# A change to a kernel

A Trainium2 kernel in raw Bass. Each change is traced through the code before it is run; then its result is given, and at the end why.

## The inputs

From the reference program:

~~~python
kernel_name = 'mk_adj_resnorm_d2_adj_r2_2f5a1f'
_drawn_inputs = setup_inputs
def setup_inputs(seed: int=0):
    np.random.seed(seed)
    _w = jnp.asarray
    def _rec_inputs():
        import jax
        import jax.numpy as jnp
        _gk = jax.random.key(seed)
        x = -9.806e-05 + 1 * jax.random.normal(jax.random.fold_in(_gk, 1), (4096, 64), jnp.float32)
        _a = jax.random.bernoulli(jax.random.fold_in(_gk, 2), 0.000488281, (4096, 4096))
        _a = jnp.logical_or(_a, jnp.swapaxes(_a, -1, -2))
        _a = jnp.logical_or(_a, jnp.eye(4096, dtype=bool))
        adj = _a.astype(jnp.int32)
        return (x, adj)
    x, adj = _rec_inputs()
    def _L0_gnn_setup():
        import jax, jax.numpy as jnp
        import numpy as np
        N = 4096
        D = 64
        NEG_INF = -9000000000000000.0
        LEAKY_SLOPE = 0.01
        key = jax.random.key(seed)
        k1, k2, k3 = jax.random.split(key, 3)
        h = jax.random.normal(k1, (N, D), dtype=jnp.float32)
        adj = jax.random.randint(k2, (N, N), 0, 2, dtype=jnp.int32)
        bound = float(np.sqrt(6.0 / (2 * D + 1)))
        a = jax.random.uniform(k3, (2 * D, 1), dtype=jnp.float32, minval=-bound, maxval=bound)
        return {'h': h, 'adj': adj, 'a': a}
    _L0_gnn_all = _L0_gnn_setup()
    _L0_gnn_in = {k: v for k, v in _L0_gnn_all.items() if k in ('a',)}
    del _L0_gnn_all
    def _L1_gnn_setup():
        import jax, jax.numpy as jnp
        import numpy as np
        ALPHA = 0.2
        NEG_INF = -9000000000000000.0
        key = jax.random.key(seed)
        k1, k2, k3, k4 = jax.random.split(key, 4)
        N, F_IN, F_OUT = (512, 64, 64)
        h = jax.random.normal(k1, (N, F_IN), dtype=jnp.float32)
        adj = jax.random.randint(k2, (N, N), 0, 2, dtype=jnp.int32)
        lim_W = 1.414 * np.sqrt(6.0 / (F_IN + F_OUT))
        W = jax.random.uniform(k3, (F_IN, F_OUT), minval=-lim_W, maxval=lim_W, dtype=jnp.float32)
        lim_a = 1.414 * np.sqrt(6.0 / (2 * F_OUT + 1))
        a = jax.random.uniform(k4, (2 * F_OUT, 1), minval=-lim_a, maxval=lim_a, dtype=jnp.float32)
        return {'h': h, 'adj': adj, 'W': W, 'a': a}
    _L1_gnn_all = _L1_gnn_setup()
    _L1_gnn_in = {k: v for k, v in _L1_gnn_all.items() if k in ('W', 'a')}
    del _L1_gnn_all
    return {'x': x, 'adj': adj, 'L0_gnn_a': _L0_gnn_in['a'], 'L1_gnn_W': _L1_gnn_in['W'], 'L1_gnn_a': _L1_gnn_in['a']}
def setup_inputs(seed=0):
    import zlib
    import numpy as np
    out = dict(_drawn_inputs(seed))
    spreads = {}
    factors = {}
    for name, (base, spread) in spreads.items():
        noise = np.random.default_rng([zlib.crc32(name.encode()), seed]).standard_normal(out[name].shape)
        drawn = base * np.exp(spread * noise) if base else spread * noise
        out[name] = jnp.asarray(drawn.astype(out[name].dtype))
    for name, factor in factors.items():
        out[name] = (out[name] * factor).astype(out[name].dtype)
    return out
~~~

## The kernel

This version passes the check below. Parts that the changes do not touch are left out, as marked.

~~~python
from contextlib import ExitStack
import concourse.bass as bass
from concourse import mybir
P = 128
N = 4096
F = 64
NQ = 8
TI = 4
KB = 8
NB = 4
ROWS = TI * P
KP = 2
NU = KB // KP
UW = KP * P
FD = F + 1
PD = F + 2
SPLIT = 3
WC = SPLIT * FD
SR = 4
MR = 2
SLOPE = (0.01, 0.2)
EPS = 1e-5
# ... lines 23 to 37 stand in the diff
ALU = mybir.AluOpType
ACT = mybir.ActivationFunctionType
# ... lines 40 to 42 left out
FP8 = mybir.dt.float8e4
E5M2 = mybir.dt.float8e5
I32 = mybir.dt.int32
U32 = mybir.dt.uint32
# ... lines 47 to 49 left out
def fast_attention(nc, x, adj, a0, w1, a1, x1_dram, out, flag, stored):
    with ExitStack() as ctx:
        def sb(name, shape, dt):
            return ctx.enter_context(nc.sbuf_tensor(name, shape, dt))
        def ps(name, shape, dt):
            return ctx.enter_context(nc.psum_tensor(name, shape, dt))
        def sem(name):
            return ctx.enter_context(nc.semaphore(name))
        mask_t = sb("mask_t", [P, NQ, NU, TI * P], U32)
        enc = sb("enc", [P, NU, TI, UW], F32)
        packs = sb("packs", [P, 2, TI, P], U32)
# ... lines 61 to 65 left out
        val = sb("val", [P, KB * NB, FD], F32)
        split = sb("split", [P, 2, NB, 2, 2, FD], F32)
# ... lines 68 to 74 left out
        ident = sb("ident", [P, P], F32)
# ... lines 76 to 84 left out
        bcol = sb("bcol", [P, 2, KB * NB], F32)
# ... lines 86 to 102 left out
        tb = ps("tb", [P, TI, P], F32)
        pg = ps("pg", [P, 512], F32)
        srcb = ps("srcb", [P, 2, 512], F32)
        x_landed = [sem(f"x_landed{i}") for i in range(XP)]
# ... lines 107 to 113 stand in the diff
        ident_zero = sem("ident_zero")
        ident_set = sem("ident_set")
# ... lines 116 to 123 left out
        d_mult = sem("d_mult")
        s_set = sem("s_set")
# ... lines 126 to 132 stand in the diff
        rows_turned = sem("rows_turned")
        xt_set = sem("xt_set")
# ... lines 135 to 147 left out
        w_prod = [sem(f"w_prod{i}") for i in range(2)]
        w_vec = sem("w_vec")
        w_act = sem("w_act")
        w_pool = sem("w_pool")
# ... lines 152 to 160 left out
        poss = sem("poss")
# ... lines 162 to 179 left out
        adj_v = adj.rearrange("(q p t) (u j) -> q u p t j", t=TI, p=P, u=NU)
        x_v = x.rearrange("(h q p t) d -> h p q (t d)", h=XP, t=TI, p=P)
# ... lines 182 to 196 stand in the diff
        pos32 = pos[:, :, :, :].rearrange("p r i b -> p r (i b)").bitcast(U32)
        neg8 = neg[:, :, :, :].bitcast(E5M2)
        pos8 = pos[:, :, :, :].bitcast(E5M2)
        part = scr[:, 0, :].rearrange("p (t s c) -> p t s c", t=TI, s=2)
        num = scr[:, 1, 0:TI * FD].rearrange("p (t c) -> p t c", t=TI)
        tmp = scr[:, 1, TI * FD:2 * TI * FD].rearrange("p (t c) -> p t c", t=TI)
# ... lines 203 to 207 left out
        def later(count):
            return not isinstance(count, int) or count > 0
# ... lines 210 to 212 left out
        def is_first(q):
            return isinstance(q, int) and q == 0
        def is_second(q):
            return isinstance(q, int) and q == 1
        def is_last_but_one(q):
            return isinstance(q, int) and q == NQ - 2
        def is_last(q):
            return isinstance(q, int) and q == NQ - 1
        def all_supertiles(eng, body):
            for layer in range(2):
                body(layer, 0)
                body(layer, 1)
                with eng.Fori(0, (NQ - 4) // 2) as i:
                    body(layer, 2 * i + 2)
# ... lines 227 to 260 stand in the diff
            if layer == 1 and is_first(q):
                eng.wait_ge(pdone[0], EPI[0] * NQ)
            elif later(q):
# ... lines 264 to 271 left out
            ops.tensor_tensor(num, num, tmp, ALU.add).then_inc(done, 1)
        def epilogue_empty_rows(eng, ops, layer, q, Q):
# ... lines 274 to 277 left out
            ops.tensor_scalar(zero_row, num[:, :, F], LEAST, None, ALU.is_lt).then_inc(done, 1)
            eng.wait_ge(done, base + 4)
            ops.tensor_tensor(den, num[:, :, F], zero_row, ALU.add).then_inc(done, 1)
            eng.wait_ge(mean_set, layer + 1)
            ops.tensor_tensor(tmpf, wide(zero_row, F), meanv[:, :].unsqueeze(1)
                                    .broadcast_to([P, TI, F]), ALU.mult).then_inc(done, 1)
            eng.wait_ge(done, base + 6)
            ops.tensor_tensor(numf, numf, tmpf, ALU.add).then_inc(done, 1)
        def epilogue_divide(eng, ops, layer, q, Q):
# ... lines 287 to 290 left out
            ops.tensor_tensor(numf, numf, wide(rden, F), ALU.mult).then_inc(done, 1)
            eng.wait_ge(done, base + 8)
            if layer == 1:
                apart(eng, q)
                ops.tensor_scalar(tmpf, numf, 0.0, None, ALU.min).then_inc(done, 1)
                eng.wait_ge(done, base + 9)
                apart(eng, q)
                ops.tensor_scalar(numf, numf, 0.0, None, ALU.max).then_inc(done, 1)
                eng.wait_ge(elu_exp, q + 1)
                apart(eng, q)
                ops.tensor_scalar(tmpf, tmpf, -1.0, None, ALU.add).then_inc(done, 1)
                eng.wait_ge(done, base + 11)
                ops.tensor_tensor(numf, numf, tmpf, ALU.add).then_inc(done, 1)
                eng.wait_ge(done, base + 12)
            if layer == 0:
                ops.tensor_tensor(numf, numf, val[:, TI * q:TI * q + TI, 0:F], ALU.add).then_inc(done, 1)
            else:
                eng.wait_ge(res_landed, 16 * (q + 1))
                ops.tensor_tensor(numf, numf, resid[:, :, :], ALU.add).then_inc(done, 1)
        def epilogue_norm(eng, ops, layer, q, Q):
# ... lines 311 to 318 left out
            ops.tensor_tensor(numf, numf, wide(mv[:, :, 0], F), ALU.subtract).then_inc(done, 1)
        def epilogue_end(eng, ops, layer, q, Q):
# ... lines 321 to 329 left out
            ops.tensor_tensor(xout[:, :, :], numf, wide(rstd, F), ALU.mult).then_inc(done, 1)
        block = ctx.enter_context(nc.Block())
# ... lines 332 to 357 left out
        def _(pool):
            nc.gpsimd.memset(ident[:, :], 0.0).then_inc(ident_zero, 1)
# ... lines 360 to 364 left out
            nc.gpsimd.affine_select(out=ident[:, :], in_=ident[:, :], compare_op=ALU.not_equal, fill=1.0,
                                    base=0, pattern=[[-1, P]], channel_multiplier=1).then_inc(ident_set, 1)
            nc.gpsimd.memset(val[:, :, F:FD], 1.0).then_inc(ones_col, 1)
# ... lines 368 to 382 stand in the diff
            for i in range(2):
                nc.gpsimd.tensor_copy(proj[i * F:(i + 1) * F, i, 0:F], wl1[i * F:(i + 1) * F, :]).then_inc(proj_low, 1)
# ... lines 385 to 387 left out
            nc.gpsimd.tensor_tensor(s_prod[:, TI:half], x_chunks[:, TI:half],
                                    att0[:, 0, :].unsqueeze(1).broadcast_to([P, half - TI, F]), ALU.mult)\
# ... lines 390 to 404 stand in the diff
                if layer == 0 and is_last(q):
                    groups = {3: (2,), 5: (3, 4, 5)}
                for k in range(KB):
                    for u in loads.get(k, ()):
                        load_adj(q + 1, u)
# ... lines 410 to 415 left out
            def change_layers():
                add_values(NQ - 2)
                pool.wait_ge(pdone[0], EPI[0] * NQ - 4)
                multiply(pool, nc.gpsimd, 1, 6)
                pool.wait_ge(pdone[0], EPI[0] * NQ - 3)
# ... lines 421 to 427 stand in the diff
                v = val[:, NB * g:NB * g + NB, 0:F]
                if g == 0:
# ... lines 430 to 435 left out
            for layer in range(2):
                for q in range(NQ):
                    if layer == 1 and is_first(q):
                        change_layers()
                    else:
# ... lines 441 to 447 stand in the diff
            nc.gpsimd.tensor_tensor(rstd, var, mhalf, ALU.pow).then_inc(rstd_end, 1)
        @block.scalar
        def _(act):
            for h in range(XP):
                act.dma_start(x_chunks[:, h * piece:(h + 1) * piece].rearrange("p (k b) d -> p k (b d)", b=NB), x_v[h])\
# ... lines 453 to 455 left out
            nc.scalar.copy(val[:, 0:half, 0:F], x_chunks[:, 0:half]).then_inc(val_set, 1)
            act.wait_ge(x_landed[2], 16)
            act.wait_ge(x_landed[3], 16)
            nc.scalar.copy(val[:, half:, 0:F], x_chunks[:, half:]).then_inc(val_set, 1)
            act.wait_ge(wt_turned, 1)
            nc.scalar.copy(wt[:, :], tb[0:F, 0, :]).then_inc(wt_copied, 1)
            def exps_of_d(layer, c0, c1, n):
                act.wait_ge(dcen_set, n + 1)
# ... lines 464 to 484 stand in the diff
                    act.wait_ge(projected, g)
                apart(act, g)
                nc.scalar.copy(xt[:, :, :], pg[:, 0:TI * F].rearrange("p (h i) -> p h i", i=P)).then_inc(xt_set, 1)
            def group_values(g):
# ... lines 489 to 493 left out
                nc.scalar.copy(vv[:, g, :, 0:F], v[:, :, 0:F]).then_inc(grp_set, 1)
                nc.scalar.copy(dd[:, g, :], v[:, :, F]).then_inc(grp_set, 1)
                nc.scalar.copy(scol[:, 1, g, :], v[:, :, F + 1]).then_inc(grp_set, 1)
# ... lines 497 to 499 left out
            def compare(layer, q, k):
                Q = NQ * layer + q
# ... lines 502 to 516 stand in the diff
            def body(layer, q):
                done = before(layer, q)
                for k in range(KB):
                    if layer == 1 and is_first(q) and k == KB - 1:
# ... lines 521 to 534 stand in the diff
                    if layer == 0 and is_second(q) and k == 0:
                        keep_parts(0, KB - 1)
                    if layer == 0 and is_second(q) and k == KB - 1:
                        exps_of_s(0, 2, NQ)
# ... lines 539 to 551 stand in the diff
                        if k == 0:
# ... lines 553 to 558 stand in the diff
                        exps_of_s(1, 0, NQ)
                    if layer == 0 and done is not None and k == 0 and not is_second(q):
# ... lines 561 to 575 left out
        @block.vector
        def _(dve):
            def look(n):
                dve.wait_ge(masked, n + 2)
# ... lines 580 to 608 stand in the diff
                                        WORD, None, ALU.bitwise_and).then_inc(masked, 1)
            def extract_first_lower():
# ... lines 611 to 617 stand in the diff
            def find_max(layer, chunks):
# ... lines 619 to 629 left out
            def clip_s(layer, q0, q1):
                flat, cs = scol[:, layer, q0:q1, :].rearrange("p q t -> p (q t)"), slice(TI * q0, TI * q1)
# ... lines 632 to 641 left out
            def set_scur(Q, layer, q):
# ... lines 643 to 654 stand in the diff
                nc.vector.tensor_tensor(w[:, :, :, 2, :], rest, top[:, :, :, 1, :], ALU.subtract)\
# ... lines 656 to 673 stand in the diff
                if layer == 1 and is_first(q):
                    dve.wait_ge(pdone[0], EPI[0] * (NQ - 1) + 2)
                elif later(q):
# ... lines 677 to 701 left out
            def judge():
                dve.wait_ge(looked, NU * NQ + 1)
# ... lines 704 to 727 left out
            def sum_d(h):
                dve.wait_ge(d_mult, h + 1)
                cs = slice(h * piece, (h + 1) * piece)
                nc.vector.tensor_reduce(dcol[:, 0, cs], d_prod[:, cs], AX.X, ALU.add).then_inc(d_set, 1)
            dve.wait_ge(x_landed[0], 16)
            times(0, piece, 1, d_prod).then_inc(d_mult, 1)
# ... lines 734 to 739 left out
            for h in range(1, XP):
                dve.wait_ge(x_landed[h], 16)
                times(h * piece, (h + 1) * piece, 1, d_prod).then_inc(d_mult, 1)
                sum_d(h)
            dve.wait_ge(d_set, XP)
# ... lines 745 to 747 left out
            for i in range(2):
                nc.vector.tensor_copy(proj[i * F:(i + 1) * F, i, F:PD], tb[i * F:(i + 1) * F, 1, 0:2])\
                    .then_inc(proj_set, 1)
# ... lines 751 to 757 stand in the diff
                done = before(1, 0)
                for k in range(KB):
                    if k == 7:
                        multiply(dve, nc.vector, 1, 7)
                        weigh(1, 7)
# ... lines 763 to 786 left out
            def body(layer, q):
# ... lines 788 to 792 left out
                for k in range(KB):
# ... lines 794 to 799 left out
                    positive(layer, q, k)
# ... lines 801 to 813 stand in the diff
                        if k % KP == 0:
                            pack(*next_pair(q, k // KP))
                        else:
                            extract(*next_pair(q, k // KP))
                    if done is not None and k == 0:
                        sum_parts(*done, range(TI // 2, TI))
                    if layer == 0 and is_first(q) and KP <= k < KB - 1:
                        weigh(0, k + 1)
                    if done is not None and done[0] == 0:
                        if k == 2:
# ... lines 824 to 835 stand in the diff
                            set_flag()
                    if layer == 1 and is_second(q) and k == 1:
                        take_mean(1)
                    if layer == 1 and is_second(q) and k == 3:
# ... lines 840 to 845 left out
                    if layer == 0 and is_second(q):
# ... lines 847 to 853 left out
                        if k == 4:
                            times(half, NQ * TI, 0, s_prod).then_inc(s_first, 1)
# ... lines 856 to 864 left out
                    if layer == 0 and is_last(q):
                        if k == 1:
                            dve.wait_ge(grp_set, 3 * (EARLY + 1))
# ... lines 868 to 870 left out
                    if layer == 0 and is_last_but_one(q):
                        if k == 0:
                            dve.wait_ge(grp_set, 3 * EARLY)
# ... lines 874 to 881 left out
            def finish():
# ... lines 883 to 895 left out
                def add_sides(t):
                    dve.wait_ge(side_scaled, t + 1)
                    nc.vector.scalar_tensor_tensor(num[:, t, :], part[:, t, 1, :], acol[:, 1, 1, q, t:t + 1],
                                                   num[:, t, :], ALU.mult, ALU.add).then_inc(tile_added, 1)
# ... lines 900 to 915 left out
                nc.vector.tensor_tensor(numf, numf, wide(rden, F), ALU.mult).then_inc(rows_end, 1)
# ... lines 917 to 924 left out
                for t in range(TI):
                    ins = nc.vector.bn_stats(bst[:, t, :], num[:, t, 0:F])
                ins.then_inc(rows_end, 1)
                dve.wait_ge(rows_end, 6)
                for t in range(TI):
                    ins = nc.vector.bn_aggr(mv[:, t, :], bst[:, t, :])
                ins.then_inc(rows_end, 1)
# ... lines 932 to 937 left out
                nc.vector.tensor_tensor(xout[:, :, :], numf, wide(rstd, F), ALU.mult).then_inc(out_end, 1)
            all_supertiles(dve, body)
# ... lines 940 to 954 stand in the diff
                    pe.wait_ge(signs, KB * (Q - 1))
                elif Q == 1:
                    pe.wait_ge(cmax_set, 1)
                for t in range(TI):
                    ins = nc.tensor.transpose(srcb[:, bank, t * P:(t + 1) * P], scur[:, t:t + 1].broadcast_to([P, P]),
                                              ident[:, :])
                ins.then_inc(spread, 1)
            def turn_stat(layer):
                pe.wait_ge(stat_set, layer + 1)
                nc.tensor.transpose(stat_bank(layer)[0:1, 0:P], stat[:, 0:1], ident[:, :]).then_inc(stat_turned, 1)
# ... lines 965 to 968 left out
            def turn_group(g):
# ... lines 970 to 977 left out
                for h in range(TI // 2):
                    ins = nc.tensor.transpose(pg[:, h * P:(h + 1) * P],
                                              xout[:, 2 * h:2 * h + 2, :].rearrange("p t d -> p (t d)"), ident[:, :])
                ins.then_inc(rows_turned, 1)
            def project_group(g):
                pe.wait_ge(xt_set, g + 1)
                for h in range(TI // 2):
                    ins = nc.tensor.matmul(pg[:, 2 * h * PD:2 * (h + 1) * PD], xt[:, h, :],
                                           proj[:, :, :].rearrange("p t c -> p (t c)"), start=True, stop=True)
                ins.then_inc(projected, 1)
            def products(layer, q, k, between):
                Q = NQ * layer + q
                u = KB * Q + k
                pe.wait_ge(poss, u + 1)
                apart(pe, q)
                if is_first(q):
                    pe.wait_ge(w_vec, WEIGH * (NQ * layer + k + 1))
                    if layer == 1 and k == KB - 1:
                        pe.wait_ge(w_pool, 1)
                    else:
                        pe.wait_ge(w_act, NQ * layer + k + 1)
                for t in range(TI):
                    if t == TI // 2:
                        between()
                    if k == 0 and later(Q):
# ... lines 1003 to 1009 stand in the diff
                            ins = nc.tensor.matmul(
                                acc[t][:, side * WC:(side + 1) * WC], m[:, t * P:(t + 1) * P, b],
                                wmov[:, layer, c, side * WC:(side + 1) * WC], start=first, stop=last, skip_group_check=True)
                    if k == KB - 1 and t < TI - 1:
                        ins.then_inc(acc_ready, 1)
# ... lines 1015 to 1021 stand in the diff
                            acc[t][:, side * WC:(side + 1) * WC], m[:, t * P:(t + 1) * P, b],
                            wmov[:, 1, c, side * WC:(side + 1) * WC], start=False, stop=last, skip_group_check=True)
                return ins
            def last_two_steps():
                u = KB * (2 * NQ - 1) + KB - 2
                pe.wait_ge(poss, u + 1)
                for t in range(TI // 2):
                    one_tile(t, KB - 2)
                pe.wait_ge(poss, u + 2)
# ... lines 1031 to 1036 left out
            def mean_pass(h):
                pe.wait_ge(x_landed[h], 16)
                ins = nc.tensor.matmul(pg[:, :], share[:, :].broadcast_to([P, P]), x_chunks[:, h * piece:(h + 1) * piece],
                                       start=h == 0, stop=h == XP - 1)
                if h == XP - 1:
                    ins.then_inc(mean_ps, 1)
# ... lines 1043 to 1046 left out
            nc.tensor.transpose(tb[0:F, 0, :], wl1[:, :], ident[:, :]).then_inc(wt_turned, 1)
            spread_rows(0, 0)
            pe.wait_ge(wt_copied, 1)
            nc.tensor.matmul(tb[:, 1, 0:2], wt[:, :], att1[:, :], start=True, stop=True).then_inc(wa_ready, 1)
            turn_stat(0)
# ... lines 1052 to 1058 stand in the diff
                done = before(layer, q)
                for k in range(KB):
# ... lines 1061 to 1067 stand in the diff
                            turn_pair(*next_pair(q, k // KP))
                        if layer == 0 and is_first(q) and k in MEAN_STEPS:
                            mean_pass(XP - len(MEAN_STEPS) + MEAN_STEPS.index(k))
                        if layer == 1 and is_second(q) and k == 0:
# ... lines 1072 to 1083 left out
                    if layer == 0 and is_last_but_one(q) and k == 1:
                        pe.wait_ge(grp_set, 3 * EARLY)
# ... lines 1086 to 1088 left out
                    if layer == 1 and is_last(q) and k == 6:
                        pe.wait_ge(ok_set, 2)
                        nc.tensor.transpose(pg[0:1, P:2 * P], ok[:, 0:1], ident[:, :]).then_inc(ok_turned, 1)
# ... lines 1092 to 1102 left out
def general_attention(nc, x, adj, a0, w1, a1, out):
# ... lines 1104 to 1107 left out
    with ExitStack() as ctx:
        def sb(name, shape, dt):
            return ctx.enter_context(nc.sbuf_tensor(name, shape, dt))
        def sem(name):
            return ctx.enter_context(nc.semaphore(name))
# ... lines 1113 to 1116 left out
        ident = sb("g_ident", [P, P], F32)
# ... lines 1118 to 1138 left out
        spread_ps = ctx.enter_context(nc.psum_tensor("g_spread_ps", [P, TI, P], F32))
        turn_ps = ctx.enter_context(nc.psum_tensor("g_turn_ps", [P, 2, TI, P], F32))
        sum_ps = ctx.enter_context(nc.psum_tensor("g_sum_ps", [P, F], F32))
# ... lines 1142 to 1155 left out
        adj_landed = sem("g_adj_landed")
# ... lines 1157 to 1173 left out
        block = ctx.enter_context(nc.Block())
# ... lines 1175 to 1217 left out
        def _(pe):
            pe.wait_ge(constants, 2)
            pe.wait_ge(landed, 16 * 4)
            for layer in range(2):
# ... lines 1222 to 1231 left out
                for g in range(G):
                    if layer or g:
                        pe.wait_ge(d_row_set, G * layer + g)
                    for t in range(TI):
                        c = TI * g + t
                        ins = nc.tensor.matmul(spread_ps[:, t, :], d_col[:, c:c + 1].broadcast_to([P, P]), ident[:, :],
                                               start=True, stop=True)
                    ins.then_inc(d_spread, 1)
                with pe.Fori(0, R) as r:
# ... lines 1241 to 1243 left out
                    def turn(g):
# ... lines 1245 to 1247 left out
                        for t in range(TI):
                            c = TI * g + t
                            ins = nc.tensor.transpose(turn_ps[:, g % 2, t, :], e[:, c * P:(c + 1) * P], ident[:, :])
                        ins.then_inc(w_turned, 1)
                    turn(0)
                    for g in range(G):
# ... lines 1254 to 1257 left out
                        for t in range(TI):
                            c = TI * g + t
                            ins = nc.tensor.matmul(sum_ps[:, :], pt[:, g % 2, t, :], values(layer)[:, c, :],
# ... lines 1261 to 1385 left out
~~~

## The check

Each version is built for the chip and then run in the instruction-level simulator with its race detector on. The run must end, and the outputs must be finite and agree with the reference within bounds. A version can fail by a data race, a semaphore race, a deadlock, NaN or inf, wrong values, a read of memory that it has not written, or a refusal by the build. The simulator fills memory that was never written with NaN and refuses most reads of bytes that still belong to an earlier tile.

## Change 1, to the kernel above

~~~diff
--- before.py
+++ after.py
@@ -23,15 +23,16 @@
 BELOW, ABOVE = -40.0, 20.0
 LEAST = 1e-30
 WORD = 0xFFFFFFFF
-NOT_BINARY = 0xD8D8D8D8
-UPPER, LOWER, LOWERED = 0xE0E0E0E0, 0x1C1C1C1C, 3
+NOT_BINARY = 0xC3C3C3C3
+NARROW = 0xC4C4C4C4
 BIT = (0x20202020, 0x04040404)
 WEAKER = 2.0 ** 7
 EPI = (13, 17)
 EARLY = 5
-LOOKS = (4, 5, 6)
-LATE_LOOKS = (2, 4, 5, 6)
-LATE = 12
+LATE_LOOKS = (0, 2, 3, 4, 5, 6)
+FIRST_LOOKS = (5, 6)
+LOADS = {1: 0, 2: 1, 6: 2, 7: 3}
+ORDER = ((0, 2, 1, 3, 4, 6, 5, 7), (0, 1, 2, 3, 4, 5, 6, 7))
 WEIGH = 2
 XP = 4
 MEAN_STEPS = (2, 4)
@@ -107,7 +108,7 @@
         val_set = sem("val_set")
         a_landed = sem("a_landed")
         w_landed = sem("w_landed")
-        adj_first = sem("adj_first")
+        adj_first = [sem(f"adj_first{i}") for i in range(KP)]
         adj_landed = [sem(f"adj_landed{i}") for i in range(NU)]
         res_landed = sem("res_landed")
         ones_set = sem("ones_set")
@@ -126,7 +127,6 @@
         proj_low = sem("proj_low")
         d_set = sem("d_set")
         looked = sem("looked")
-        lowered = sem("lowered")
         packed = sem("packed")
         turned = sem("turned")
         masked = sem("masked")
@@ -182,15 +182,16 @@
         x1_v = x1_dram.rearrange("(q p t) d -> q p (t d)", t=TI, p=P)
         out_v = out.rearrange("(q p t) d -> q p (t d)", t=TI, p=P)
         half, piece = NQ * TI // 2, NQ * TI // XP
-        def parts_of(layer, g):
-            return split[:, g % 2]
-        def weights_of(layer, g):
+        def parts_of(i):
+            return split[:, i % 2]
+        def weights_of(layer, i):
+            g = block_at(layer, i)
             return wmov[:, layer, NB * g:NB * g + NB]
-        def top_of(layer, g):
-            return parts_of(layer, g).rearrange("p b s r c -> p (b s r c)").bitcast(BF16)\
+        def top_of(i):
+            return parts_of(i).rearrange("p b s r c -> p (b s r c)").bitcast(BF16)\
                 .rearrange("p (b s r c h) -> p b s r c h", b=NB, s=2, r=2, h=2)[:, :, :, :, :, 1]
         lone_mean = enc[:, 0, 0, :].rearrange("p (t d) -> p t d", d=F)
-        enc8 = enc[:, :, :, :].bitcast(FP8)
+        enc8 = [enc[:, u, :, :].bitcast(E5M2 if u % 2 else FP8) for u in range(NU)]
         encw = enc[:, :, :, :].bitcast(U32)
         mask_pairs = mask_t[:, :, :, :].rearrange("p q u i -> p (q u) i")
         neg32 = neg[:, :, :, :].rearrange("p r i b -> p r (i b)").bitcast(U32)
@@ -227,34 +228,44 @@
                     body(layer, 2 * i + 3)
                 body(layer, NQ - 2)
                 body(layer, NQ - 1)
-        def pieces(q, u):
-            return NU * q + u + 2
-        def next_pair(q, u):
-            return (q, u + 1) if u < NU - 1 else (q + 1, 0)
+        def pieces(q, m):
+            return NU * q + m + 2
+        def next_pair(q, m):
+            return (q, m + 1) if m < NU - 1 else (q + 1, 0)
+        def block_at(layer, k):
+            return ORDER[layer][k]
+        def mask_at(block):
+            u, half = block // KP, block % KP
+            return KP * (u // 2) + half, u % 2
+        def landed_of(m):
+            return KP * (m // KP), m % KP
+        def is_weak(g):
+            return mask_at(g)[1] == 1
         def b_lots(layer, g):
             if layer == 0:
-                return 2 if g == 0 else 3
-            return 6 if g < EARLY else {EARLY: 9, EARLY + 1: 11, EARLY + 2: 14}[g]
+                return 3 if is_weak(g) else 2
+            return 6 if g < EARLY else {EARLY: 8, EARLY + 1: 11, EARLY + 2: 14}[g]
         def s_lots(layer, q):
             return 6 if layer else 2 if q < 2 else 4
         def before(layer, q):
             if is_first(q):
                 return None if layer == 0 else (0, NQ - 1, NQ - 1)
             return layer, q - 1, NQ * layer + q - 1
-        def multiply(eng, ops, layer, g):
-            n = NQ * layer + g
+        def multiply(eng, ops, layer, i):
+            n = NQ * layer + i
+            g = block_at(layer, i)
             cs = slice(NB * g, NB * g + NB)
             if layer == 1:
                 eng.wait_ge(grp_set, 3 * (g + 1))
-            elif g:
-                eng.wait_ge(poss, max(g - 1, 1))
+            elif i:
+                eng.wait_ge(poss, max(i - 1, 1))
             eng.wait_ge(b_set, b_lots(layer, g))
             if n > 1:
                 eng.wait_ge(w_vec, WEIGH * (n - 1))
                 eng.wait_ge(w_act, n - 1)
-            ops.tensor_tensor(parts_of(layer, g)[:, :, :, 0, :], val[:, cs, :].unsqueeze(2).broadcast_to([P, NB, 2, FD]),
+            ops.tensor_tensor(parts_of(i)[:, :, :, 0, :], val[:, cs, :].unsqueeze(2).broadcast_to([P, NB, 2, FD]),
                               bcol[:, :, cs].rearrange("p s b -> p b s").unsqueeze(3).broadcast_to([P, NB, 2, FD]),
-                              ALU.mult).then_inc(w_prod[g % 2], 1)
+                              ALU.mult).then_inc(w_prod[i % 2], 1)
         def epilogue_sums(eng, ops, layer, q, Q):
             done, base = pdone[layer], EPI[layer] * q
             numf, tmpf = num[:, :, 0:F], tmp[:, :, 0:F]
@@ -368,15 +379,19 @@
             nc.gpsimd.memset(proj[:, :, :], 0.0).then_inc(proj_zero, 1)
             pool.wait_ge(ones_set, 3)
             def load_adj(q, u):
+                if is_second(q):
+                    pool.wait_ge(turned, KP)
                 if later(q):
-                    pool.wait_ge(packed, pieces(q - 1, u))
-                nc.gpsimd.dma_start(enc8[:, u, :, :], adj_v[q, u]).then_inc(adj_landed[u], 16)
+                    pool.wait_ge(packed, NU * (q - 1) + KP * (u // 2) + 1)
+                nc.gpsimd.dma_start(enc8[u], adj_v[q, u]).then_inc(adj_landed[u], 16)
             pool.wait_ge(x_landed[0], 16)
             cut = P * NB
-            nc.gpsimd.dma_start(enc8[:, 0, :, 0:cut], adj_v[0, 0][:, :, 0:cut]).then_inc(adj_first, 16)
-            nc.gpsimd.dma_start(enc8[:, 0, :, cut:], adj_v[0, 0][:, :, cut:]).then_inc(adj_landed[0], 16)
+            for u in range(KP):
+                nc.gpsimd.dma_start(enc8[u][:, :, 0:cut], adj_v[0, u][:, :, 0:cut]).then_inc(adj_first[u], 16)
             pool.wait_ge(x_landed[2], 16)
-            for u in range(1, NU):
+            for u in range(KP):
+                nc.gpsimd.dma_start(enc8[u][:, :, cut:], adj_v[0, u][:, :, cut:]).then_inc(adj_landed[u], 16)
+            for u in range(KP, NU):
                 load_adj(0, u)
             pool.wait_ge(w_landed, 16 * 4)
             pool.wait_ge(proj_zero, 1)
@@ -390,15 +405,15 @@
                 .then_inc(s_next, 1)
             pool.wait_ge(val_set, 2)
             pool.wait_ge(ones_col, 1)
-            for g in range(KB):
-                multiply(pool, nc.gpsimd, 0, g)
-                if g % KP == 1:
-                    load_adj(1, g // KP)
+            for i in range(KB):
+                multiply(pool, nc.gpsimd, 0, i)
+                if i in LOADS:
+                    load_adj(1, LOADS[i])
             def body(layer, q):
                 done = before(layer, q)
                 stages = {0: epilogue_sums, 1: epilogue_empty_rows, 2: epilogue_divide, 4: epilogue_norm,
                           5: epilogue_end}
-                loads = {0: (0,), 2: (1,), 4: (2,), 6: (3,)} if layer == 0 and not (is_first(q) or is_last(q)) else {}
+                loads = {0: (0,), 1: (1,), 4: (2,), 5: (3,)} if layer == 0 and not (is_first(q) or is_last(q)) else {}
                 groups = {}
                 if layer == 0 and is_last_but_one(q):
                     groups = {3: (0,), 5: (1,)}
@@ -421,7 +436,7 @@
                 nc.gpsimd.tensor_tensor(rstd, var, mhalf, ALU.pow).then_inc(pdone[0], 1)
                 w = weights_of(1, 7).rearrange("p b (s c) -> p b s c", s=2)[:, :, :, 0:2 * FD]
                 pool.wait_ge(w_vec, WEIGH * (NQ + 7) + 1)
-                nc.gpsimd.tensor_copy(w, top_of(1, 7).rearrange("p b s r c -> p b s (r c)")).then_inc(w_pool, 1)
+                nc.gpsimd.tensor_copy(w, top_of(7).rearrange("p b s r c -> p b s (r c)")).then_inc(w_pool, 1)
                 add_values(NQ - 1)
             def add_values(g):
                 pool.wait_ge(grp_set, 3 * g + 1)
@@ -441,7 +456,7 @@
                         body(layer, q)
             pool.wait_ge(mean_set, 2)
             pool.wait_ge(lone_set, 1)
-            pool.wait_ge(packed, pieces(NQ - 1, NU - 1))
+            pool.wait_ge(packed, NU * NQ - 1)
             nc.gpsimd.tensor_tensor(lone_mean, wide(lone[:, :], F), meanv[:, :].unsqueeze(1).broadcast_to([P, TI, F]),
                                     ALU.mult).then_inc(lone_mean_set, 1)
             pool.wait_ge(var_end, 1)
@@ -464,21 +479,22 @@
                 nc.scalar.activation(bcol[:, 0, c0:c1], dcen[:, c0:c1], ACT.Exp).then_inc(b_set, 1)
                 nc.scalar.activation(bcol[:, 1, c0:c1], dcen[:, c0:c1], ACT.Exp, scale=SLOPE[layer])\
                     .then_inc(b_set, 1)
-            def even_out(c0, c1, sets):
-                g0, g1 = c0 // NB, c1 // NB
-                weak = bcol[:, :, :].rearrange("p s (g b) -> p s g b", b=NB)[:, :, g0 + 1 - g0 % 2:g1:2, :]
+            def even_out(weak, sets):
                 act.wait_ge(b_set, sets)
                 nc.scalar.activation(weak, weak, ACT.Copy, scale=WEAKER).then_inc(b_set, 1)
+            both_weak = bcol[:, :, :].rearrange("p s (h r) -> p s h r", h=2)[:, :, :, KP * NB:2 * KP * NB]
+            def weak_groups(g0, g1):
+                return bcol[:, :, NB * g0:NB * g1]
             def exps_of_s(layer, q0, q1):
                 act.wait_ge(scen_set, s_lots(layer, q0))
                 for side, scale in ((0, 1 - SLOPE[layer]), (1, SLOPE[layer] - 1)):
                     nc.scalar.activation(acol[:, layer, side, q0:q1, :].rearrange("p q t -> p (q t)"),
                                          scen[:, side, TI * q0:TI * q1], ACT.Exp, scale=scale).then_inc(a_set, 1)
-            def keep_parts(layer, g):
-                n = NQ * layer + g
-                w = weights_of(layer, g).rearrange("p b (s c) -> p b s c", s=2)[:, :, :, 0:2 * FD]
+            def keep_parts(layer, i):
+                n = NQ * layer + i
+                w = weights_of(layer, i).rearrange("p b (s c) -> p b s c", s=2)[:, :, :, 0:2 * FD]
                 act.wait_ge(w_vec, WEIGH * n + 1)
-                nc.scalar.copy(w, top_of(layer, g).rearrange("p b s r c -> p b s (r c)")).then_inc(w_act, 1)
+                nc.scalar.copy(w, top_of(i).rearrange("p b s r c -> p b s (r c)")).then_inc(w_act, 1)
             def copy_turned(g):
                 act.wait_ge(rows_turned, g + 1)
                 if later(g):
@@ -502,15 +518,14 @@
                 u = KB * Q + k
                 if k == 0:
                     act.wait_ge(spread, Q + 1)
-                    if layer == 0 and is_first(q):
-                        act.wait_ge(d_set, 1)
-                if layer == 0 and is_first(q) and k % KP == 0:
-                    act.wait_ge(d_set, k // KP + 1)
+                g = block_at(layer, k)
+                if layer == 0 and is_first(q):
+                    act.wait_ge(d_set, g // KP + 1)
                 if later(u - SR + 1):
                     act.wait_ge(mm_done, u - SR + 1)
                 apart(act, q)
                 for b in range(NB):
-                    c = NB * k + b
+                    c = NB * g + b
                     ins = nc.scalar.activation(neg[:, k % SR, :, b], srcb[:, q % 2, :], ACT.Sign,
                                                bias=dcol[:, layer, c:c + 1])
                 ins.then_inc(signs, 1)
@@ -521,14 +536,14 @@
                         copy_turned(NQ - 1)
                         group_values(NQ - 1)
                         exps_of_d(1, NB * (NQ - 1), NB * NQ, 4)
-                        even_out(NB * (NQ - 1), NB * NQ, 13)
+                        even_out(weak_groups(NQ - 1, NQ), 13)
                     compare(layer, q, k)
                     if layer == 0 and is_first(q):
                         if k == 0:
                             exps_of_d(0, 0, KB * NB, 0)
                         else:
                             if k == 1:
-                                even_out(0, KB * NB, 2)
+                                even_out(both_weak, 2)
                             keep_parts(0, k - 1)
                         if k == 6:
                             exps_of_s(0, 0, 2)
@@ -539,13 +554,12 @@
                     if layer == 0 and is_last_but_one(q):
                         if k == 3:
                             exps_of_d(1, 0, NB * EARLY, 1)
-                            even_out(0, NB * EARLY, 5)
+                            even_out(weak_groups(KP, 2 * KP), 5)
                         if k == 6:
                             keep_parts(1, 0)
                     if layer == 0 and is_last(q):
                         if k == 4:
                             exps_of_d(1, NB * EARLY, NB * (EARLY + 1), 2)
-                            even_out(NB * EARLY, NB * (EARLY + 1), 8)
                         if k == 6:
                             keep_parts(1, 2)
                     if layer == 1 and is_first(q):
@@ -553,6 +567,7 @@
                             group_values(NQ - 2)
                         if k == 2:
                             exps_of_d(1, NB * (NQ - 2), NB * (NQ - 1), 3)
+                            even_out(weak_groups(NQ - 2, NQ - 1), 10)
                         if k in (0, 1, 6):
                             keep_parts(1, {0: 4, 1: 5, 6: 6}[k])
                     if layer == 1 and is_second(q) and k == 1:
@@ -580,29 +595,21 @@
                 dve.wait_ge(looked, n + 1)
                 nc.vector.scalar_tensor_tensor(odd[:, :], mask_pairs[:, n, :], NOT_BINARY, odd[:, :],
                                                ALU.bitwise_and, ALU.bitwise_or).then_inc(looked, 1)
-            def lower(q, u, piece, made):
-                dve.wait_ge(adj_landed[u], 16 * (q + 1))
-                if later(piece - 1):
-                    dve.wait_ge(turned, piece - 1)
+            def pack(q, m):
+                u, half = landed_of(m)
+                for v in (u, u + 1):
+                    dve.wait_ge(adj_landed[v], 16 * (q + 1))
+                if later(NU * q + m - 1):
+                    dve.wait_ge(turned, NU * q + m)
                 apart(dve, q)
-                nc.vector.tensor_scalar(packs[:, (u + 1) % 2, :, :], encw[:, u, :, P:UW], LOWERED, LOWER,
-                                        ALU.logical_shift_right, ALU.bitwise_and)\
-                    .then_inc(made, 1)
-            def pack(q, u):
-                lower(q, u, pieces(q, u) - 1, lowered)
-                dve.wait_ge(lowered, NU * q + u)
-                nc.vector.scalar_tensor_tensor(packs[:, (u + 1) % 2, :, :], encw[:, u, :, 0:P], UPPER,
-                                               packs[:, (u + 1) % 2, :, :], ALU.bitwise_and, ALU.bitwise_or)\
+                nc.vector.scalar_tensor_tensor(packs[:, m % 2, :, :], encw[:, u + 1, :, half * P:(half + 1) * P], NARROW,
+                                               encw[:, u, :, half * P:(half + 1) * P], ALU.bitwise_and, ALU.bitwise_or)\
                     .then_inc(packed, 1)
-            def extract(q, u):
-                dve.wait_ge(turned, pieces(q, u))
+            def extract(q, m):
+                dve.wait_ge(turned, pieces(q, m))
                 apart(dve, q)
-                nc.vector.tensor_scalar(mask_t[:, q, u, :], tb[:, :, :].rearrange("p t i -> p (t i)").bitcast(U32),
+                nc.vector.tensor_scalar(mask_t[:, q, m, :], tb[:, :, :].rearrange("p t i -> p (t i)").bitcast(U32),
                                         WORD, None, ALU.bitwise_and).then_inc(masked, 1)
-            def pack_first_upper():
-                dve.wait_ge(adj_first, 16)
-                nc.vector.tensor_scalar(packs[:, 0, :, :], encw[:, 0, :, 0:P], UPPER, None, ALU.bitwise_and)\
-                    .then_inc(packed, 1)
             def extract_first_upper():
                 dve.wait_ge(turned, 1)
                 nc.vector.tensor_scalar(mask_t[:, 0, 0, :], tb[:, :, :].rearrange("p t i -> p (t i)").bitcast(U32),
@@ -611,7 +618,7 @@
                 dve.wait_ge(turned, 2)
                 dve.wait_ge(masked, 1)
                 nc.vector.scalar_tensor_tensor(mask_t[:, 0, 0, :],
-                                               tb[:, :, :].rearrange("p t i -> p (t i)").bitcast(U32), WORD,
+                                               tb[:, :, :].rearrange("p t i -> p (t i)").bitcast(U32), NARROW,
                                                mask_t[:, 0, 0, :], ALU.bitwise_and, ALU.bitwise_or).then_inc(masked, 1)
             def over_rows(a, tiles):
                 return a.unsqueeze(1).broadcast_to([P, tiles, F])
@@ -643,12 +650,12 @@
                 if later(Q):
                     dve.wait_ge(spread, Q)
                 nc.vector.tensor_copy(scur[:, :], scol[:, layer, q, :]).then_inc(scur_set, 1)
-            def weigh(layer, g):
-                n = NQ * layer + g
-                both, top = parts_of(layer, g), top_of(layer, g)
+            def weigh(layer, i):
+                n = NQ * layer + i
+                both, top = parts_of(i), top_of(i)
                 rest = both[:, :, :, 1, :]
-                w = weights_of(layer, g).rearrange("p b (s r c) -> p b s r c", s=2, r=SPLIT)
-                dve.wait_ge(w_prod[g % 2], n // 2 + 1)
+                w = weights_of(layer, i).rearrange("p b (s r c) -> p b s r c", s=2, r=SPLIT)
+                dve.wait_ge(w_prod[i % 2], n // 2 + 1)
                 nc.vector.tensor_tensor(rest, both[:, :, :, 0, :], top[:, :, :, 0, :], ALU.subtract)\
                     .then_inc(w_vec, 1)
                 dve.wait_ge(w_vec, WEIGH * n + 1)
@@ -656,18 +663,20 @@
                     .then_inc(w_vec, 1)
             def negative(layer, q, k):
                 u = KB * (NQ * layer + q) + k
+                m, bit = mask_at(block_at(layer, k))
                 dve.wait_ge(signs, u + 1)
                 if layer == 0:
-                    dve.wait_ge(masked, 1 if is_first(q) and k == 0 else pieces(q, k // KP))
-                nc.vector.scalar_tensor_tensor(neg32[:, k % SR, :], mask_t[:, q, k // KP, :], BIT[k % KP],
+                    dve.wait_ge(masked, 1 if is_first(q) and k == 0 else pieces(q, m))
+                nc.vector.scalar_tensor_tensor(neg32[:, k % SR, :], mask_t[:, q, m, :], BIT[bit],
                                                neg32[:, k % SR, :], ALU.bitwise_and, ALU.bitwise_and)\
                     .then_inc(negs, 1)
             def positive(layer, q, k):
                 u = KB * (NQ * layer + q) + k
+                m, bit = mask_at(block_at(layer, k))
                 if later(u - MR + 1):
                     dve.wait_ge(mm_done, u - MR + 1)
                 dve.wait_ge(negs, u + 1)
-                nc.vector.scalar_tensor_tensor(pos32[:, k % MR, :], mask_t[:, q, k // KP, :], BIT[k % KP],
+                nc.vector.scalar_tensor_tensor(pos32[:, k % MR, :], mask_t[:, q, m, :], BIT[bit],
                                                neg32[:, k % SR, :], ALU.bitwise_and, ALU.bitwise_xor)\
                     .then_inc(poss, 1)
             def sum_parts(layer, q, Q, tiles=range(TI)):
@@ -751,7 +760,6 @@
             spread_max(0)
             take_max(0)
             centre(0, 0, KB * NB)
-            pack_first_upper()
             extract_first_upper()
             weigh(0, 0)
             def change_layers():
@@ -801,13 +809,10 @@
                     if done is not None and k == 0:
                         sum_parts(*done, range(0, TI // 2))
                     if layer == 0 and is_first(q) and k < KP:
-                        if k == 0:
-                            lower(0, 0, 1, packed)
-                        else:
-                            pack(0, 1)
                         weigh(0, k + 1)
                         if k == 0:
                             extract_first_lower()
+                            pack(0, 1)
                         else:
                             extract(0, 1)
                     elif layer == 0 and not (is_last(q) and k >= KB - KP):
@@ -824,12 +829,11 @@
                             take_reciprocal(*done[0:2])
                         if k == 3:
                             take_stats(*done)
-                    if layer == 0 and not (is_first(q) or is_second(q) or is_last_but_one(q) or is_last(q)):
-                        if k in LOOKS:
-                            look(3 * q - 6 + LOOKS.index(k))
                     if layer == 1 and not is_first(q):
+                        if k in FIRST_LOOKS and is_second(q):
+                            look(FIRST_LOOKS.index(k))
                         if k in LATE_LOOKS and not (is_second(q) or is_last(q)):
-                            look(4 * q - 8 + (LATE + LATE_LOOKS.index(k)))
+                            look(6 * q - 12 + len(FIRST_LOOKS) + LATE_LOOKS.index(k))
                         if is_last(q) and k == 3:
                             judge()
                         if is_last(q) and k == KB - 1:
@@ -940,15 +944,18 @@
             finish()
         @block.tensor
         def _(pe):
-            def turn_masks(half, piece):
-                pe.wait_ge(packed, piece + 1)
+            def turn_words(words, piece):
                 if later(piece):
                     pe.wait_ge(masked, piece)
                 for t in range(TI):
-                    ins = nc.tensor.transpose(tb[:, t, :], packs[:, half, t, :].bitcast(F32), ident[:, :])
+                    ins = nc.tensor.transpose(tb[:, t, :], words[:, t, :], ident[:, :])
                 ins.then_inc(turned, 1)
-            def turn_pair(q, u):
-                turn_masks((u + 1) % 2, pieces(q, u) - 1)
+            def turn_first(i):
+                pe.wait_ge(adj_first[i], 16)
+                turn_words(enc[:, i, :, 0:P], i)
+            def turn_pair(q, m):
+                pe.wait_ge(packed, NU * q + m)
+                turn_words(packs[:, m % 2, :, :].bitcast(F32), pieces(q, m) - 1)
             def spread_rows(Q, bank):
                 pe.wait_ge(scur_set, Q + 1)
                 if later(Q - 1):
@@ -1003,7 +1010,7 @@
                         pe.wait_ge(acc_free, TI * (Q - 1) + t + 1)
                         apart(pe, q)
                     for b in range(NB):
-                        c = NB * k + b
+                        c = NB * block_at(layer, k) + b
                         for side, m in enumerate((pos8[:, k % MR], neg8[:, k % SR])):
                             first = k == 0 and b == 0 and side == 0
                             last = k == KB - 1 and b == NB - 1 and side == 1
@@ -1015,7 +1022,7 @@
                 ins.then_inc(mm_done, 1)
             def one_tile(t, k):
                 for b in range(NB):
-                    c = NB * k + b
+                    c = NB * block_at(1, k) + b
                     for side, m in enumerate((pos8[:, k % MR], neg8[:, k % SR])):
                         last = k == KB - 1 and b == NB - 1 and side == 1
                         ins = nc.tensor.matmul(
@@ -1052,7 +1059,7 @@
             spread_stat(0)
             pe.wait_ge(proj_set, 2)
             pe.wait_ge(proj_low, 2)
-            turn_masks(0, 0)
+            turn_first(0)
             mean_pass(1)
             def body(layer, q):
                 Q = NQ * layer + q
@@ -1061,7 +1068,7 @@
                     def between():
                         if layer == 0 and is_first(q) and k < KP:
                             if k == 0:
-                                turn_masks(1, 1)
+                                turn_first(1)
                             else:
                                 turn_pair(0, 1)
                         elif layer == 0 and k % KP == 0 and not (is_last(q) and k == KB - KP):
~~~

### Trace

1. The hunks in order.
 - Constants: `NOT_BINARY` 0xC3 bytes, new `NARROW` 0xC4 bytes, `LOADS`, `ORDER`; `LOOKS`, `LATE`, `UPPER`, `LOWER` leave.
 - Semaphores: `adj_first` becomes two, `lowered` goes.
 - `enc8` becomes a list, E5M2 for odd u and FP8 e4m3 for even u.
 - Helpers `block_at`, `mask_at`, `landed_of`, `is_weak`; `b_lots` and `multiply` re-indexed.
 - Pool: `load_adj` waits, split first loads, `LOADS`.
 - Act: `even_out` over weak groups, `compare` by block.
 - DVE: `pack`, `extract`, masks, `look` schedule. PE: `turn_first`, `turn_words`, `turn_pair`, `block_at` in products.

2. Encodings. Integer 1 cast to e4m3 (bias 7) is 0x38; to e5m2 (bias 15) it is 0x3C. `pack` computes (odd & 0xC4) | even: 0x3C & 0xC4 = 0x04, so the byte is 0x38 | 0x04 = 0x3C with both set, 0x38 with the even alone, 0x04 with the odd alone. `BIT` is (0x20, 0x04): 0x38 has 0x20 and lacks 0x04; 0x04 has the other. `NOT_BINARY` 0xC3 is clear of 0x3C. An even value of 2 is 0x40, caught by 0xC3; an odd 2 in e5m2 is 0x40, kept by 0xC4. The binary input decodes properly.

3. Does the PE transpose keep these bits as F32? A word has bytes from {0, 0x04, 0x38, 0x3C}; the exponent of 0x3C3C3C3C is ordinary, and a word with top byte 0 and next byte 0x38 has exponent bits 0 and is subnormal. The old packed bytes 0x20, 0x1C and the like gave subnormals too when the top byte was zero. No NaN pattern arises, since no byte reaches 0x7F. `turn_first` transposes raw `enc`, bytes 0x38 or 0x3C: finite. For the first piece mask = even | (turned odd & NARROW) in `extract_first_lower`, the same result as step 2.

4. Which block has which mask? Load u covers columns u*1024 onward; `UW`=256 words per tile row, KP=2 blocks per load. Block g: u=g//2, half=g%2, mask m = 2*(u//2)+half, bit u%2. Blocks 0,1,2,3 give (0,0),(1,0),(0,1),(1,1); blocks 4..7 give (2,0),(3,0),(2,1),(3,1). `pack(q,m)` takes `landed_of(m)` = (2*(m//2), m%2) and words half*128 on of u and u+1: matches. `turn_first(i)` turns `enc[:, i, :, 0:P]`, blocks 0 and 2, into m=0. Correct.

5. Is the scaling by `WEAKER` consistent? Bit 0x20 in E5M2 is exponent 8, 2^-7; 0x04 is exponent 1, 2^-14. The ratio is 2^7, so bit-1 groups need 2^7. `is_weak(g)` is g in 2,3,6,7. `both_weak` splits 32 columns into h=2 of 16 and takes r 8..16, groups 2,3,6,7. Layer 1: `weak_groups(2,4)` early, (6,7) at k==2, (7,8) at the end. All right.

6. `b_set` counts. Layer 0: two exps make 2, even_out 3. Layer 1: exps of EARLY 5, even_out waits 5, makes 6; group 5 exps makes 8; group 6 exps 10, even_out waits 10, makes 11; group 7 exps 13, even_out waits 13, makes 14. `b_lots` = 6, 8, 11, 14. Groups 0,1 in layer 0 read `bcol` with wait 2 while even_out writes groups 2,3,6,7: disjoint columns.

7. `ORDER[0]` = (0,2,1,3,4,6,5,7): position 1 is block 2, mask 0 bit 1, needing `masked` 2 = pieces(0,0). Position 2, block 1, mask 1, needs pieces(0,1)=3. For q=0: masked 1 is extract_first_upper, 2 extract_first_lower at k=0, 3 `extract(0,1)` at k=1. At DVE's k=1 the order is negative, positive, then extract; `negative` for k=1 wants masked 2, issued at k=0. If a look-ahead negative(k+1) sits in lines 794 to 799, k=1's negative would run before extract_first_lower; the old code had the same structure, with k=1 in old code reading mask piece (0,0) also needing pieces(0,0)=2. The need by position is unchanged: m for k is 0,0,1,1,2,2,3,3, equal to k//KP. `negative` and `positive` in layer 1 use natural order with masks complete.

8. `turned` and `packed` counts. turn_first(0), turn_first(1) make turned 1,2; pack(0,1) is packed 1. Then pack(q,m) gives packed NU*q+m; `turn_pair` waits that. Its turned index pieces = NU*q+m+2, `extract` waits it; `turn_words` waits masked >= pieces-1. pack(0,1) slot 1; pack(0,2) slot 0. pack's WAR wait: turned >= NU*q+m, the turn of pack m-2 has index NU*q+m-2+2. Matches. For m=1, q=0: `later(0)` false, no previous slot user. m=2: waits turned 2; slot 0 is fresh. Good.

9. Does pack(0,1) at k=0 deadlock? It needs `adj_landed[0]` and [1] at 16; those loads need x_landed only. PE turn_first(1) happens in `between` of k=0, needing masked 1 and adj_first[1]; extract_first_lower waits turned 2 and precedes pack(0,1) on DVE. PE products(0,0,0) needs poss 1, which was issued before; turn_first(1) follows. Then PE at k=1 turn_pair(0,1) waits packed 1: given. DVE's extract(0,1) at k=1 needs turned 3, from PE's k=1 between, which needs poss 2, w_vec for 2 weighs and w_act 2: weigh(0,1) was at k=0; keep_parts(0,1) on Act at k=2 after compare(0,2). That needs signs slots, SR=4. DVE weigh(0,2) precedes extract. Its multiply i=2 on Pool waits poss 1 and w_vec 2, w_act 1, b_lots(1)=2. Open.

10. `load_adj(1, LOADS[i])`. i=1: u=0, waits turned 2 (both raw PE reads done) and packed NU*0+0+1 = 1. Packed m=0 never happens; u=0,1 bytes are read by turn_first and pack(0,1). pack(0,1) at packed 1 covers half 1, and turned 2 covers half 0. Columns of half 0 beyond: P words = 128 words = 512 bytes, `cut`=512. OK. Does Pool deadlock at i=1? Pool must later supply multiply i=2; weigh(0,2) on DVE at k=1 waits it. turned 2 and packed 1 come from DVE k=0 (before weigh(0,2)): weigh(0,1) needs multiply i=1, already issued before the load. Fine. i=6: u=2, waits packed 3 = pack(0,3). next_pair packs at even k: k=2 packs (0,2), k=4 packs (0,3). Multiply i=7 is needed by weigh(0,7) at k=6, after k=4. Multiply 6 waits poss 5; fine.

11. For q≥1, load_adj(q+1,u): packed >= NU*q + 2*(u//2) + 1, so pack(q,1) for u 0,1 and pack(q,3) for u 2,3. `packed` of (q,m) is NU*q+m. Pack of (q,1) occurs at k=0 of q and (q,0) at k=6 of q-1, so both are before. The `is_second` wait holds only when q is an integer 1, right for q=1 only. Loads at 0,1,4,5 come after those packs. In q=1..6 the load for q+1 is done; pack(q+1,0) at k=6 requires loads 0 and 1, sent at k=0,1. Good.

12. The `enc` tail: `lone_mean` writes enc[:,0,0,:] after packed NU*NQ-1 = 31 = pack(7,3). Last packs at q=7: k=0 (7,1), k=2 (7,2), k=4 (7,3). All reads of enc done.

13. `look`: n covers pairs. look(n) takes `mask_pairs[:, n, :]`, waits masked n+2, and counts looked. FIRST_LOOKS at layer 1 q=1 gives n=0,1; q=2..6 gives 6q-12+2+index: 2..7, then up to 6*6-12+2+5 = 31. Total 32; judge waits NU*NQ+1 = 33. Matches. Even if the `LATE_LOOKS` index inside Fori is an expression, it is affine.

14. Operand legality. The first scalar_tensor_tensor in `pack` has U32 views of SBUF on one partition start; the DMA casts int32 to E5M2 from gpsimd, which the Trainium skill (DMA: Bandwidth & Descriptors) limits to SWDGE, met. The whole DMA loads read 4-row [P,TI,1024] as before. `turn_words` on `enc` in F32 with identity F32 is legal.
 Does `enc[:, u, :, :].bitcast` give [P, TI, 1024]? Yes, 256 words times 4. `adj_v[q,u]` is [P,TI,1024].

15. Does the byte within a word map to b as before? enc words half*128+j hold bytes; word index times 4 + b. `m[:, t*P.., b]` and c = NB*g+b follow the block, and `compare` uses c too; dcol's column order for block g is unseen but previously k had the same meaning. Weight block i goes to wmov at `block_at`. top_of(7) with weights_of(1,7), identity order. `compare` waits d_set g//2+1: position 1, block 2 needs d_set 2, summed before DVE's body. 

16. `parts_of(i)` parity: n//2+1 by position i, with `w_prod[i%2]`. Remaining poss wait by position. Riskiest access: the reload of `enc[0:2]` beside PE's raw transposes, closed by `turned` >= 2 and `packed` >= 1. The count and order tests all close, so the forecast is that it passes.

Verdict before the run: it passes the check (chance of passing: 77 in 100).

### Result

The version passed the check. It also gave the right result on a Trainium2 chip.

## Why change 1 passed

A near version deadlocked:

~~~text
DeadlockException: Deadlock detected!
simulate(): machine quiescent with 45 timeline(s) still parked — deadlock:
  core 0 I-1422: parked on SemWait { wait: SyncWait { sync_type: semaphore, id: 164, ant_name: Some("mm_done"), wait_mode: sem_ge_reg, wait_value: None, wait_reg: Some("Activation_tmp_1419") }, receive_overhead_ns: 4 }
  core 0 I-2692: parked on SemWait { wait: SyncWait { sync_type: semaphore, id: 130, ant_name: Some("looked"), wait_mode: sem_ge_imm, wait_value: Some(31), wait_reg: None }, receive_overhead_ns: 7 }
[cut]
~~~

From that version to this one:

~~~diff
--- before.py
+++ after.py
@@ -31,5 +31,5 @@
 EARLY = 5
 LATE_LOOKS = (0, 2, 3, 4, 5, 6)
-MIDDLE_LOOKS, LAST_LOOKS = (5, 6), 6 * 5
+FIRST_LOOKS = (5, 6)
 LOADS = {1: 0, 2: 1, 6: 2, 7: 3}
 ORDER = ((0, 2, 1, 3, 4, 6, 5, 7), (0, 1, 2, 3, 4, 5, 6, 7))
@@ -831,8 +831,8 @@
                             take_stats(*done)
                     if layer == 1 and not is_first(q):
-                        if k in MIDDLE_LOOKS and is_second(q):
-                            look(LAST_LOOKS + MIDDLE_LOOKS.index(k))
+                        if k in FIRST_LOOKS and is_second(q):
+                            look(FIRST_LOOKS.index(k))
                         if k in LATE_LOOKS and not (is_second(q) or is_last(q)):
-                            look(6 * q - 12 + LATE_LOOKS.index(k))
+                            look(6 * q - 12 + len(FIRST_LOOKS) + LATE_LOOKS.index(k))
                         if is_last(q) and k == 3:
                             judge()
~~~

The place that could most easily break is the order of the looks. In `look(n)`, DVE does `dve.wait_ge(looked, n + 1)` and then adds one to `looked`, so each look waits on the one before and DVE must issue them with n rising by one. This rule is in the code.

Here `look(FIRST_LOOKS.index(k))` issues n = 0, 1 at layer 1, q = 1. Then `look(6 * q - 12 + len(FIRST_LOOKS) + LATE_LOOKS.index(k))` issues 2 to 7 at q = 2 and 26 to 31 at q = 6. With n = 31 the last look brings `looked` to 33, which `judge` awaits as `NU * NQ + 1`.

The near version issued `look(LAST_LOOKS + MIDDLE_LOOKS.index(k))` first, n = 30, hence `looked` at least 31. Looks 0 to 29 came only from later supertiles on that same DVE stream, so the wait could never end. I-2692 is parked on `looked` with value 31, exactly this. I-1422, parked on `mm_done`, is likely downstream: the products need `poss`, which DVE no longer raises. Dropping `LAST_LOOKS` starts the q = 1 looks at n = 0, which removes the wait that could not be met, and `len(FIRST_LOOKS)` shifts the later numbers by two so that they follow on.

The trace in hindsight. Step 13 decided it by listing 0, 1, then 2 to 7, up to 31, and the total 32. It left out that each look also waits for `looked` n + 1, so it showed the count and not why the order matters.

Step 3 is false in "old packed bytes 0x20, 0x1C": 0x1C was the mask, and 0x38 >> 3 = 0x07, masked to 0x04. Step 9 is false in "those loads need x_landed only": Pool first waits for `ones_set` 3. Step 10 is false in "turned 2 and packed 1 come from DVE k=0": PE raises `turned`.

Step 7's look-ahead is a guess on left-out lines. The pass settles step 9's "Open".

To carry over. When numbered steps on one engine each wait for the count left by the step before, and a change moves some to another loop trip, write out the numbers in issue order. A right total does not show that the first wait can be met.
